# A change to a kernel

A Trainium2 kernel in raw Bass. Each change is traced through the code before it is run; then its result is given, and at the end why.

## The inputs

From the reference program:

~~~python
kernel_name = 'mk_conv_seq_d2_conv_nchw96_679cf8'
~~~

The reference program's inputs, by name, type and shape:

~~~text
x: float32 [32, 96, 56, 56]
L0_conv_conv_w: float32 [96, 1, 7, 7]
L0_conv_conv_b: float32 [96]
L0_conv_ln_g: float32 [96]
L0_conv_ln_b: float32 [96]
L0_conv_w1: float32 [96, 384]
L0_conv_b1: float32 [384]
L0_conv_w2: float32 [384, 96]
L0_conv_b2: float32 [96]
L0_conv_layer_scale: float32 [96, 1, 1]
L1_conv_conv_w: float32 [96, 1, 5, 5]
L1_conv_conv_b: float32 [96]
L1_conv_x_proj_w: float32 [14, 96]
L1_conv_dt_w: float32 [96, 6]
L1_conv_dt_b: float32 [96]
L1_conv_A_logs: float32 [96, 4]
L1_conv_Ds: float32 [96]
~~~

## The kernel

This version passes the check below. Parts that the changes do not touch are left out, as marked.

~~~python
from contextlib import ExitStack
import numpy as np
import concourse.bass as bass
from concourse import mybir
F32 = mybir.dt.float32
F32R = mybir.dt.float32r
ALU = mybir.AluOpType
ACT = mybir.ActivationFunctionType
AX_X = mybir.AxisListType.X
ds = bass.ds
IMAGES, C, H, W = 32, 96, 56, 56
L = H * W
GI = 4
GROUPS = IMAGES // GI
ROWS = 2
TOK = ROWS * W
IMG_BLK = H // ROWS
BLOCKS = GI * IMG_BLK
BLKS = 4
BT = BLKS * TOK
BANDS = L // BT
UNITS = GI * BANDS
BANK = 512
CQ = 4
# ... lines 25 to 44 left out
CB = 32
CBS = C // CB
TURNS2 = 2
TW2 = NWIN2 // TURNS2
SLOTS2 = 3
# ... lines 50 to 58 stand in the diff
LOG_EPS = float(np.log(np.float32(EPS)))
TILES = GI * C // 128
# ... lines 61 to 68 stand in the diff
    a, z = part * TW, min((part + 1) * TW, NWIN1)
    return (win[:, :, i, a:z].rearrange("p c w -> p w c"),
            ps_stage[n % 2][0:WIN1, 0:(z - a) * C].rearrange("p (w c) -> p w c", c=C))
def layer0(nc, groups, x, t1, consts, x1):
    xrow = x.rearrange("b c h w -> (b c) (h w)")
    ximg = x.rearrange("b c h w -> (b c) h w")
    with ExitStack() as ctx:
        def sb(name, shape, dt=F32):
            return ctx.enter_context(nc.sbuf_tensor(name, shape, dt))
        def pb(name):
            return ctx.enter_context(nc.psum_tensor(name, [128, BANK], F32))
        def sem(name):
            return ctx.enter_context(nc.semaphore(name))
        ident = sb("ident1", [128, 128])
# ... lines 83 to 119 left out
        prepared = sem("prepared")
# ... lines 121 to 166 left out
        PREPARED = 5
        last = groups - 1
        @block.sync
        def _(sp):
# ... lines 171 to 180 left out
            def load_image(f, i):
                sp.dma_start(xpad[:, PAD1:PAD1 + H, PAD1:PAD1 + W],
                             ximg[ds((f * GI + i) * C, C), :, :]).then_inc(xpad_ready, 16)
# ... lines 184 to 196 left out
            for dst, src in loads[1:]:
                sp.dma_start(dst, src).then_inc(consts_in, 16)
# ... lines 199 to 202 left out
            def group(g, more):
                if more:
                    sp.wait_ge(win_turned, (g + 1) * TURNS)
                    load_image(g + 1, 0)
                for q in range(QUNITS):
                    if more or q + SLOTS1 < QUNITS:
                        sp.wait_ge(conv_done, g * QUNITS + q + 1)
                        load_taps((q + SLOTS1) % QUNITS)
                for u in range(UNITS):
                    if more and (u == 0 or u % BANDS == BANDS - 1) and (u + 1) // BANDS + 1 < GI:
                        i = (u + 1) // BANDS + 1
                        sp.wait_ge(win_turned, (g + 1) * TURNS + TURNS1 * i)
                        load_image(g + 1, i)
                    sp.wait_ge(x1_done, g * UNITS + u + 1)
                    sp.dma_start(x1[ds((g * GI + u // BANDS) * C, C), (u % BANDS) * BT:(u % BANDS + 1) * BT],
                                 x1o[u % 2][:, :]).then_inc(x1_stored[u % 2], 16)
                    if u + 2 < UNITS:
                        load_xres(g, u + 2)
                    elif more:
                        load_xres(g + 1, u + 2 - UNITS)
# ... lines 223 to 226 left out
            for p in range(2):
                sp.wait_ge(x1_stored[p], 16 * (groups * UNITS // 2 + 1))
# ... lines 229 to 242 left out
            def group(g):
                rstd(g, 0)
                rstd(g, 1)
                for u in range(UNITS):
                    h_low_part(g, u)
                    for c, step in ln_at[u]:
                        if step == 4:
                            rstd(g, c)
# ... lines 251 to 373 left out
        def _(act):
            def keep_windows(f, n):
                act.wait_ge(win_turned, f * TURNS + n + 1)
                nc.scalar.activation(*window_copy(win, ps_stage, n), ACT.Copy).then_inc(win_kept_act, 1)
# ... lines 378 to 381 left out
            def hn_high_part(g, u):
                act.wait_ge(back_done, g * UNITS + u + 1)
                nc.scalar.activation(hn_high[u % 2][:, :], ps_back[u % 2][0:C, 0:BT],
                                     ACT.Copy).then_inc(hn_high_ready, 1)
            def gelu(g, u):
                if u >= 2:
                    act.wait_ge(down_done, g * UNITS + u - 1)
                for t in range(FT):
                    act.wait_ge(up_done, (g * UNITS + u) * FT + t + 1)
                    nc.scalar.activation(act_h[u % 2][:, t, :], ps_up[t][:, 0:BT], ACT.Gelu,
                                         bias=b1[:, t:t + 1]).then_inc(gelu_done, 1)
            def h_high_part(g, u, t):
                act.wait_ge(gelu_done, (g * UNITS + u) * FT + t + 1)
                nc.scalar.activation(h_high[u % 2][:, t, :], act_h[u % 2][:, t, :], ACT.Copy).then_inc(h_high_ready, 1)
            def group(g, more):
                act.preload_act_table_set("gelu_and_others")
                if more:
                    keep_windows(g + 1, 1)
                square(g, 0)
                if more:
                    keep_windows(g + 1, 3)
                square(g, 1)
                hn_high_part(g, 0)
                if more:
                    keep_windows(g + 1, 5)
                for u in range(UNITS):
                    gelu(g, u)
                    if more and u == 0:
                        keep_windows(g + 1, 7)
                    if u + 1 < UNITS:
                        hn_high_part(g, u + 1)
                    for t in range(FS):
                        h_high_part(g, u, t)
                    if more and u in TURN:
                        keep_windows(g + 1, TURN[u] + 1)
                    for c in range(2, CHUNKS):
                        if first_unit[c] - 3 == u:
                            square(g, c)
            for n in range(1, TURNS, 2):
                keep_windows(0, n)
            act.wait_ge(prepared, PREPARED)
# ... lines 423 to 427 left out
        def _(pe):
            def turn_windows(f, first, n):
                i, part = n // TURNS1, n % TURNS1
                if part == 0:
                    pe.wait_ge(xpad_ready, (f * GI + i + 1) * 16)
# ... lines 433 to 440 left out
                mm.then_inc(win_turned, 1)
            def convolve(g):
                pe.wait_ge(win_kept_dve, (g + 1) * (TURNS // 2))
                pe.wait_ge(win_kept_act, (g + 1) * (TURNS // 2))
                for q in range(QUNITS):
# ... lines 446 to 455 left out
                    mm.then_inc(conv_done, 1)
            def back(g, u):
# ... lines 458 to 463 left out
                mm.then_inc(back_done, 1)
# ... lines 465 to 476 left out
            def down(g, u):
# ... lines 478 to 490 left out
                mm.then_inc(down_done, 1)
            def group(g, more):
                convolve(g)
                if more:
                    for n in range(4):
                        turn_windows(g + 1, False, n)
                back(g, 0)
                if more:
                    for n in (4, 5):
                        turn_windows(g + 1, False, n)
                for u in range(UNITS):
                    up(g, u)
                    if more and u == 0:
                        for n in (6, 7):
                            turn_windows(g + 1, False, n)
                    if u + 1 < UNITS:
                        back(g, u + 1)
                    if more and u in TURN:
                        turn_windows(g + 1, False, TURN[u])
                        turn_windows(g + 1, False, TURN[u] + 1)
                    if u > 0:
                        down(g, u - 1)
                down(g, UNITS - 1)
# ... lines 514 to 517 left out
            for t in range(FT):
                mm = nc.tensor.matmul(ps_down[:, t:t + 1], w1[:, t * 128:(t + 1) * 128], shift[:, 0:1],
                                      start=True, stop=True)
            mm.then_inc(shift_done, 1)
            pe.wait_ge(prepared, PREPARED)
# ... lines 523 to 526 left out
def layer1(nc, groups, x1, t2, consts, out):
    x1img = x1.rearrange("r (h w) -> r h w", h=H)
    with ExitStack() as ctx:
        def sb(name, shape, dt=F32):
            return ctx.enter_context(nc.sbuf_tensor(name, shape, dt))
        def pb(name):
            return ctx.enter_context(nc.psum_tensor(name, [128, BANK], F32))
        def sem(name):
            return ctx.enter_context(nc.semaphore(name))
        ident = sb("ident2", [128, 128])
# ... lines 537 to 550 stand in the diff
        taps = [sb(f"taps2_{i}", [128, CQ, KT2, TOK]) for i in range(SLOTS2)]
        conv = sb("conv2", [TOK, IMG_BLK, GI * C])
        xs = sb("xs", [128, TILES, L])
# ... lines 554 to 576 stand in the diff
        taps_ready = [sem(f"taps2_ready{i}") for i in range(SLOTS2)]
# ... lines 578 to 582 left out
        xd_ready = sem("xd_ready")
# ... lines 584 to 589 left out
        z_step = sem("z_step")
        delta_ready = sem("delta_ready")
        dxs_ready = sem("dxs_ready")
        d_a_ready = sem("d_a_ready")
        b_ready = sem("b_ready")
        c_ready = sem("c_ready")
        clipped = sem("clipped")
        q_done = sem("q_done")
# ... lines 598 to 615 stand in the diff
        KEPT = (BANDS - 1) * STEPS
        FRONT = CBS * (GI * TURNS2 + CB // CQ)
        turns = [[("turn", cb, i, p) for i in range(GI) for p in range(TURNS2)] for cb in range(CBS)]
        units = list(turns[0])
        assert len(turns[0]) == CB // CQ
# ... lines 621 to 626 left out
        assert len(pieces) <= S - STEPS
        last_piece = {i: s for s, (i, _) in enumerate(pieces)}
# ... lines 629 to 645 stand in the diff
            return (g, b + 1) if b + 1 < BANDS else (g + 1, 0)
        @block.sync
        def _(sp):
            sp.dma_start(ident[:, :], consts["ident"]).then_inc(ident_in, 16)
# ... lines 650 to 656 stand in the diff
                if k >= SLABS:
                    sp.wait_ge(front_done, f * FRONT + turn_unit[k - SLABS] + 1)
                elif not first:
                    sp.wait_ge(front_done, (f - 1) * FRONT + turn_unit[k - SLABS] + 1)
                rows = slice(CB * (k % SLABS), CB * (k % SLABS) + CB)
# ... lines 662 to 674 left out
            for n, (load, k, _) in enumerate(loads):
                if n == SLABS:
                    for dst, src in small:
                        sp.dma_start(dst, src).then_inc(consts_in, 16)
                load(0, True, k)
            def store(g, r):
                b, t = r // TILES, r % TILES
                sp.wait_ge(y_kept, g * RUNS + r + 2)
                sp.dma_start(out.rearrange("(i c) l -> i c l", c=C)[ds(g * GI, GI), t * CB:(t + 1) * CB,
                                                                    b * BT:(b + 1) * BT],
                             y[r % 2][:, :]).then_inc(y_stored[r % 2], 16)
# ... lines 686 to 688 left out
            def group(g, ahead):
                todo = loads[SLABS:] if ahead else []
                for s in range(S):
                    if ahead == 2 and s == S - 2 * STEPS:
                        first_slabs(g + 2)
# ... lines 694 to 701 stand in the diff
            if last > 1:
                with sp.Fori(0, last - 1) as g:
                    group(g, 2)
            if last:
                group(last - 1, 1)
            group(last, 0)
            for p in range(2):
                sp.wait_ge(y_stored[p], (groups * ((RUNS + 1 - p) // 2) + 1) * 16)
        @block.gpsimd
        def _(pool):
# ... lines 712 to 774 stand in the diff
            group(last, False)
        @block.vector
        def _(dve):
            for border in (xpad[:, 0:PAD2, :], xpad[:, PAD2 + H:, :],
                           xpad[:, PAD2:PAD2 + H, 0:PAD2], xpad[:, PAD2:PAD2 + H, PAD2 + W:]):
# ... lines 780 to 786 stand in the diff
            for t in range(TILES):
                nc.vector.tensor_scalar(skip[:, t, :], ident[:, :], ds_col[:, t:t + 1], None,
                                        ALU.mult).then_inc(prepared, 1)
            dve.wait_ge(dtw_high, 1)
# ... lines 791 to 845 stand in the diff
                kind, cb, k, p = units[i]
                act.wait_ge(front_done, f * FRONT + i + 1)
                if kind == "turn":
                    src = ps_front[i % 2][0:WIN2, 0:TW2 * CB].rearrange("p (w c) -> p w c", c=CB)
                    dst = win[cb % 2][:, :, k, p * TW2:(p + 1) * TW2].rearrange("p c w -> p w c")
                else:
                    src = ps_front[i % 2][0:TOK, 0:CQ * BLOCKS].rearrange("p (c i b) -> p c i b", c=CQ, i=GI)
                    dst = conv[:, :, cb * 128:(cb + 1) * 128].rearrange("p b (i c) -> p c i b",
                                                                        i=GI)[:, k * CQ:(k + 1) * CQ, :, :]
                nc.scalar.activation(dst, src, ACT.Copy).then_inc(front_kept, 1)
            def silus(f, lo, hi):
                act.preload_act_table_set("silu_and_others")
                for r in range(lo, hi):
                    b, t = r // TILES, r % TILES
                    act.wait_ge(back_done, f * RUNS + r + 1)
                    nc.scalar.activation(xs[:, t, b * BT:(b + 1) * BT], back_banks[r % 4][:, 0:BT], ACT.Silu,
                                         bias=conv_bias[:, t:t + 1]).then_inc(xs_kept, 1)
                act.preload_act_table_set("natural_log_exp_and_others")
            def keep_xd(f, b, first=False):
# ... lines 865 to 888 stand in the diff
                    act.wait_ge(delta_ready, g * RUNS + s // N + 1)
                if not first:
                    act.wait_ge(h_done, g * S + s - DA_SLOTS + 2)
                nc.scalar.activation(d_a[s % DA_SLOTS][:, :], delta[:, t, :], ACT.Relu, bias=log_eps[:, 0:1],
                                     scale=a_neg[:, t, n:n + 1]).then_inc(clipped, 1)
# ... lines 894 to 907 stand in the diff
                for s in range(S):
                    b, j = s // STEPS, s % STEPS
                    f, fb = next_band(g, b)
                    ahead = s + DA_SLOTS - 1
                    if more or ahead < S:
# ... lines 913 to 922 stand in the diff
                        if j == XD_AT:
                            keep_xd(f, fb)
                        if j - 1 in Z_AT[b]:
                            softplus(f, fb, Z_AT[b].index(j - 1), True)
                        if j in Z_AT[b]:
                            softplus(f, fb, Z_AT[b].index(j), False)
                    if more and b + 1 == BANDS and j in silu_at:
                        silus(f, *silu_at[j])
                keep_y(g, RUNS - 1)
            act.preload_act_table_set("natural_log_exp_and_others")
            act.wait_ge(consts_in, CONSTS)
            nc.scalar.activation(a_neg[:, :, :], a_neg[:, :, :], ACT.Exp).then_inc(a_ready, 1)
            for i in range(FRONT):
                keep_front(0, i)
            act.wait_ge(prepared, PREPARED)
# ... lines 938 to 942 left out
            for s in range(DA_SLOTS - 1):
                clip_a(0, s, True)
            for s in range(DA_SLOTS - 1):
# ... lines 946 to 951 stand in the diff
            group(last, False)
        @block.tensor
        def _(pe):
            def front_waits(f, i, first=False):
# ... lines 956 to 961 stand in the diff
                    if i >= 2:
# ... lines 963 to 967 left out
            def front(i, piece):
                kind, cb, k, p = units[i]
                if kind == "turn":
                    slab = cb * GI + k
                    rows = slice(CB * (slab % SLABS), CB * (slab % SLABS) + CB)
                    pixels = xpad[rows, :, :].rearrange("p r w -> p (r w)")
                    for w in range(TW2):
                        mm = nc.tensor.transpose(ps_front[i % 2][0:WIN2, w * CB:(w + 1) * CB],
                                                 pixels[:, (p * TW2 + w) * WIN2:(p * TW2 + w + 1) * WIN2],
                                                 ident[rows, rows])
                else:
                    n = cb * (CB // CQ) + k
                    for c in range(piece * CQ // HALVES, (piece + 1) * CQ // HALVES):
                        for w in range(KT2):
                            mm = nc.tensor.matmul(
# ... lines 983 to 986 left out
                if kind == "turn" or piece == HALVES - 1:
                    mm.then_inc(front_done, 1)
            def back(f, r, first=False):
                b, t = r // TILES, r % TILES
# ... lines 991 to 999 stand in the diff
                    mm = nc.tensor.transpose(back_banks[r % 4][:, j * TOK:(j + 1) * TOK],
                                             conv[:, b * BLKS + j, t * 128:(t + 1) * 128], ident[0:TOK, 0:TOK])
                mm.then_inc(back_done, 1)
            def project(f, b, t, first=False):
# ... lines 1004 to 1038 stand in the diff
                if n == 0:
# ... lines 1040 to 1061 stand in the diff
                    elif more:
                        if j == XD_AT - 1:
                            for t in range(TILES):
                                project(f, fb, t)
                        for r in back_at.get(j, ()):
# ... lines 1067 to 1075 stand in the diff
                    front_waits(0, i, True)
                front(i, piece)
            pe.wait_ge(prepared, PREPARED)
            for r in range(RUNS):
                back(0, r, True)
# ... lines 1081 to 1089 stand in the diff
            group(last, False)
def banded(w, k):
# ... lines 1092 to 1099 left out
def lay_out(i):
    image, channel = np.divmod(np.arange(128), CB)
    def rows(a):
        a = a.reshape((TILES, CB) + a.shape[1:]).swapaxes(0, 1)
        return np.ascontiguousarray(np.tile(a, (GI,) + (1,) * (a.ndim - 1)))
# ... lines 1105 to 1111 stand in the diff
            for p in range(128):
                m, c = image[p], t * CB + channel[p]
                for n in range(N):
                    for k in range(2):
# ... lines 1116 to 1126 stand in the diff
        "ln_g": i["L0_conv_ln_g"], "ln_b": i["L0_conv_ln_b"], "ls": i["L0_conv_layer_scale"].reshape(C),
# ... lines 1128 to 1134 stand in the diff
    x1 = nc.dram_tensor("x1_dram", (IMAGES * C, L), F32, kind="Internal").ap()
    layer0(nc, groups, a["x"], a["t1"], a, x1)
    layer1(nc, groups, x1, a["t2"], a, out)
# ... lines 1138 to 1148 left out
~~~

## The check

Each version is built for the chip and then run in the instruction-level simulator with its race detector on. The run must end, and the outputs must be finite and agree with the reference within bounds. A version can fail by a data race, a semaphore race, a deadlock, NaN or inf, wrong values, a read of memory that it has not written, or a refusal by the build. The simulator fills memory that was never written with NaN and refuses most reads of bytes that still belong to an earlier tile.

## Change 1, to the kernel above

~~~diff
--- before.py
+++ after.py
@@ -50,9 +50,12 @@
 HALVES = 2
 SLABS = 3
 AHEAD = 5
-ZSTEPS = 4
-U_SLOTS = 4
-U_AHEAD = U_SLOTS - 1
+ZSTEPS = 3
+U_SLOTS = 3
+U_AHEAD = U_SLOTS
+H_SLOTS = 4
+Y_LAG = 2
+Z_SLOTS = 2
 DA_SLOTS = 4
 N, R = 4, 6
 EPS = 1e-9
@@ -61,8 +64,9 @@
 STEPS = TILES * N
 XB = 32
 DT0 = 4 * GI
+ONE = DT0 + 2 * R
 XD = N * XB
-assert GI == N and DT0 + 2 * R <= XB
+assert GI == N and ONE < XB
 assert TILES == CBS and GI * CB == 128
 def window_copy(win, ps_stage, n):
     i, part = n // TURNS1, n % TURNS1
@@ -537,14 +541,13 @@
         xproj = sb("xproj", [128, TILES, XD])
         dtw = [sb(f"dtw_{part}", [XD, TILES, 128], F32R) for part in ("high", "low")]
         sel = sb("sel", [XD, 2, 128], F32R)
-        low_rows = sb("low_rows", [XD, 1])
+        low_rows = sb("low_rows", [XD, 2])
         skip = sb("skip", [128, TILES, 128])
         ds_col = sb("ds_col", [128, TILES])
-        dt_bias = sb("dt_bias", [128, TILES])
         conv_bias = sb("conv_bias", [128, TILES])
         a_neg = sb("a_neg", [128, TILES, N])
         zeros = sb("zeros", [128, STEPS])
-        log_eps = sb("log_eps", [128, 2])
+        log_eps = sb("log_eps", [128, 1])
         q_first = sb("q_first", [128, STEPS])
         xpad = sb("x1pad", [C, H + 2 * PAD2, COLS2])
         win = [sb(f"win2_{i}", [WIN2, CB, GI, NWIN2]) for i in range(2)]
@@ -554,23 +557,23 @@
         xd = sb("xd", [XD, BT])
         high = sb("high", [XD, BT], F32R)
         parts = [sb(f"parts{i}", [XD, BT], F32R) for i in range(3)]
-        z_pos = sb("z_pos", [128, TILES, BT])
-        z_log = sb("z_log", [128, TILES, BT])
+        z_log = [sb(f"z_log{i}", [128, BT]) for i in range(Z_SLOTS)]
         delta = sb("delta", [128, TILES, BT])
         dxs = sb("dxs", [128, TILES, BT])
         d_a = [sb(f"d_a{i}", [128, BT]) for i in range(DA_SLOTS)]
         b_rows = [sb(f"b_rows{i}", [128, BT]) for i in range(N)]
         u = [sb(f"u{i}", [128, BT]) for i in range(U_SLOTS)]
-        hc = [sb(f"hc{i}", [128, BT]) for i in range(2)]
+        c_rows = [sb(f"c_rows{i}", [128, BT]) for i in range(N)]
+        h = [sb(f"h{i}", [128, BT]) for i in range(H_SLOTS)]
         q_last = sb("q_last", [128, STEPS])
         y = [sb(f"y{i}", [128, BT]) for i in range(2)]
         ps_front = [pb(f"ps_front{i}") for i in range(2)]
         ps_prep = [pb(f"ps_prep{i}") for i in range(2)]
-        ps_b = pb("ps_b")
-        ps_q = pb("ps_q")
-        h_last = ps_q[:, BT + 1:BT + 1 + STEPS]
-        ps_c = pb("ps_c")
+        ps_bc = pb("ps_bc")
+        ps_q = [pb(f"ps_q{i}") for i in range(2)]
         ps_y = pb("ps_y")
+        no_q = ps_q[0][:, BT:BT + 1]
+        h_last = ps_q[0][:, BT + 1:BT + 1 + STEPS]
         consts_in = sem("consts2_in")
         prepared = sem("prepared2")
         slab_ready = [sem(f"slab_ready{i}") for i in range(SLABS)]
@@ -598,18 +601,19 @@
         u_done = sem("u_done")
         gated = sem("gated")
         b_kept = sem("b_kept")
+        c_kept = sem("c_kept")
         h_done = sem("h_done")
         hc_done = sem("hc_done")
         q_kept = sem("q_kept")
         h_kept = sem("h_kept")
-        y_done = sem("y_done")
+        y_added = sem("y_added")
         y_kept = sem("y_kept")
         y_stored = [sem(f"y_stored{i}") for i in range(2)]
         block = ctx.enter_context(nc.Block())
         last = groups - 1
-        CONSTS = 16 * 8
+        CONSTS = 16 * 7
         BORDERS = 4
-        PREPARED = 5 + TILES + 3
+        PREPARED = 4 + TILES + 3
         S = BANDS * STEPS
         RUNS = BANDS * TILES
         B_UNITS = BANDS * N
@@ -629,17 +633,21 @@
         step_of = [s for s, (i, piece) in enumerate(pieces) if piece == 0]
         turn_unit = [units.index(("turn", k // GI, k % GI, TURNS2 - 1)) for k in range(CBS * GI)]
         conv_unit = [units.index(("conv", k // (CB // CQ), k % (CB // CQ), 0)) for k in range(QUNITS)]
-        back_at = {0: range(0, TILES), 8: range(TILES, TILES + 4), 9: range(TILES + 4, 12), 11: range(12, RUNS)}
-        silu_at = {0: (0, TILES), 9: (TILES, 12), 11: (12, RUNS)}
+        back_at = {0: range(0, TILES), 9: range(TILES, TILES + 4), 10: range(TILES + 4, 12), 11: range(12, RUNS)}
+        silu_at = {0: (0, TILES), 10: (TILES, 12), 11: (12, RUNS)}
         back_banks = ps_prep + ps_front
         PROJECT_AT = (0, 1, 2)
         XD_AT = 3
         SPLIT_AT = 4
         DELTA_AT = [(4, 6, 8)] * (BANDS - 1) + [(4, 5, 6)]
         Z_AT = [(5, 7, 9)] * (BANDS - 1) + [(5, 6, 7)]
-        SUM_AT = (7, 9, 11)
-        SPREAD_AT = (6, 7, 8, 9)
-        KEEP_B_AT = (7, 8, 9, 10)
+        SUM_AT = [(7, 9, 11)] * (BANDS - 1) + [(7, 8, 9)]
+        DXS_AT = (8, 10, 11)
+        SPREAD_B_AT, KEEP_B_AT = (6, 7, 8, 9), (7, 8, 9, 10)
+        SPREAD_C_AT, KEEP_C_AT = (10, 11), (11,)
+        SPREAD_C_NOW, KEEP_C_NOW = {0: 2, 1: 3}, {0: 1, 1: 2, 2: 3}
+        def z_bank(b, t):
+            return ps_front[0] if b == 0 and t == 2 else ps_prep[(1 + t) % 2]
         def parts_slot(b):
             return 2 if b == 0 else b % 2
         def next_band(g, b):
@@ -650,7 +658,7 @@
             small = [(xproj[:, :, :], consts["xproj"]),
                      (xs[:, 0, 0:2 * 128], consts["sel"]),
                      (xs[:, 1, 0:TILES * 128], consts["dtw"]),
-                     (ds_col[:, :], consts["ds"]), (dt_bias[:, :], consts["dt_bias"]),
+                     (ds_col[:, :], consts["ds"]),
                      (conv_bias[:, :], consts["cb2"]), (low_rows[:, :], consts["low_rows"]),
                      (a_neg[:, :, :], consts["a_logs"])]
             def load_slab(f, first, k):
@@ -694,8 +702,8 @@
                     while todo and step_of[todo[0][2]] <= s + AHEAD:
                         load, k, _ = todo.pop(0)
                         load(g + 1, False, k)
-                    if s >= N + 2 and (s - N - 2) % N == 0:
-                        store(g, (s - N - 2) // N)
+                    if s >= N + Y_LAG + 1 and (s - N - Y_LAG - 1) % N == 0:
+                        store(g, (s - N - Y_LAG - 1) // N)
                 store(g, RUNS - 1)
             if last:
                 first_slabs(1)
@@ -712,63 +720,64 @@
             nc.gpsimd.memset(zeros[:, :], 0.0).then_inc(prepared, 1)
             nc.gpsimd.memset(q_first[:, :], float(np.float32(1) / np.float32(EPS))).then_inc(prepared, 1)
             nc.gpsimd.memset(log_eps[:, 0:1], -LOG_EPS).then_inc(prepared, 1)
-            nc.gpsimd.memset(log_eps[:, 1:2], LOG_EPS).then_inc(prepared, 1)
             pool.sem_inc(y_stored[0], 16)
             pool.sem_inc(y_stored[1], 16)
             pool.sem_inc(y_kept, 1)
             pool.sem_inc(h_done, 1)
             pool.sem_inc(gated, 1)
+            pool.sem_inc(hc_done, N)
+            pool.sem_inc(y_added, H_SLOTS)
             pool.wait_ge(prepared, PREPARED)
-            def add(o, a, b):
-                return nc.gpsimd.tensor_tensor(o, a, b, ALU.add)
             def split(f, b):
                 pool.wait_ge(xd_ready, (f * BANDS + b + 1) * 2)
                 nc.gpsimd.tensor_tensor(parts[parts_slot(b)][:, :], xd[:, :], high[:, :],
                                         ALU.subtract).then_inc(parts_ready, 1)
-            def sum_delta(f, b, t, first=False):
-                pool.wait_ge(z_step, (f * RUNS + b * TILES + t + 1) * ZSTEPS)
+            def times_x(f, b, t, first=False):
+                pool.wait_ge(delta_ready, f * RUNS + b * TILES + t + 1)
                 if not first:
-                    pool.wait_ge(d_a_ready, (f * BANDS + b - 1) * STEPS + (t + 1) * N)
                     pool.wait_ge(u_done, (f * BANDS + b - 1) * STEPS + (t + 1) * N)
-                add(delta[:, t, :], z_pos[:, t, :], z_log[:, t, :]).then_inc(delta_ready, 1)
-            def times_x(f, b, t):
-                pool.wait_ge(delta_ready, f * RUNS + b * TILES + t + 1)
                 nc.gpsimd.tensor_tensor(dxs[:, t, :], delta[:, t, :], xs[:, t, b * BT:(b + 1) * BT],
                                         ALU.mult).then_inc(dxs_ready, 1)
-            def times_b(g, s):
+            def times_b(g, s, first=False):
                 b, t, n = s // STEPS, s % STEPS // N, s % N
                 if t == 0:
                     pool.wait_ge(b_kept, g * B_UNITS + b * N + n + 1)
-                if U_SLOTS <= s < U_SLOTS + KEPT:
-                    pool.wait_ge(h_kept, g * KEPT + s - U_SLOTS + 1)
                 if n == 0:
                     pool.wait_ge(dxs_ready, g * RUNS + s // N + 1)
+                if not first:
+                    pool.wait_ge(gated, g * S + s - U_SLOTS + 2)
                 nc.gpsimd.tensor_tensor(u[s % U_SLOTS][:, :], dxs[:, t, :], b_rows[n][:, :],
                                         ALU.mult).then_inc(u_done, 1)
+            def times_c(g, s):
+                b, t, n = s // STEPS, s % STEPS // N, s % N
+                if t == 0:
+                    pool.wait_ge(c_kept, g * B_UNITS + b * N + n + 1)
+                pool.wait_ge(h_done, g * S + s + 2)
+                if b + 1 < BANDS:
+                    pool.wait_ge(h_kept, g * KEPT + s + 1)
+                nc.gpsimd.tensor_tensor(h[s % H_SLOTS][:, :], h[s % H_SLOTS][:, :], c_rows[n][:, :],
+                                        ALU.mult).then_inc(hc_done, 1)
             def group(g, more):
                 for s in range(S):
                     b, j = s // STEPS, s % STEPS
                     f, fb = next_band(g, b)
                     prepare = more or b + 1 < BANDS
+                    if s > 0:
+                        times_c(g, s - 1)
                     if prepare and j == SPLIT_AT:
                         split(f, fb)
-                    if prepare and j in SUM_AT:
-                        sum_delta(f, fb, SUM_AT.index(j))
-                    if prepare and j - 1 in SUM_AT:
-                        times_x(f, fb, SUM_AT.index(j - 1))
-                    pool.wait_ge(h_done, g * S + s + 2)
+                    if prepare and j in DXS_AT:
+                        times_x(f, fb, DXS_AT.index(j))
                     if s + U_AHEAD < S:
                         times_b(g, s + U_AHEAD)
                     elif more:
                         times_b(g + 1, s + U_AHEAD - S)
-                    if prepare and j == STEPS - 1:
-                        times_x(f, fb, TILES - 1)
+                times_c(g, S - 1)
             split(0, 0)
             for t in range(TILES):
-                sum_delta(0, 0, t, True)
-                times_x(0, 0, t)
+                times_x(0, 0, t, True)
             for s in range(U_AHEAD):
-                times_b(0, s)
+                times_b(0, s, True)
             if last:
                 with pool.Fori(0, last) as g:
                     group(g, True)
@@ -780,7 +789,7 @@
                 nc.vector.memset(border, 0.0).then_inc(xpad_zero, 1)
             dve.wait_ge(consts_in, CONSTS)
             staged = xs[:, 1, 0:TILES * 128].rearrange("p (t q) -> p t q", t=TILES)
-            nc.vector.memset(ps_q[:, BT:BT + 1], 0.0).then_inc(prepared, 1)
+            nc.vector.memset(no_q, 0.0).then_inc(prepared, 1)
             nc.vector.tensor_copy(sel[:, :, :].rearrange("p k q -> p (k q)"),
                                   xs[:, 0, 0:2 * 128]).then_inc(prepared, 1)
             nc.vector.tensor_copy(dtw[0][:, :, :], staged).then_inc(dtw_high, 1)
@@ -791,55 +800,72 @@
             nc.vector.tensor_tensor(dtw[1][:, :, :], staged, dtw[0][:, :, :], ALU.subtract).then_inc(prepared, 1)
             dve.wait_ge(a_ready, 1)
             nc.vector.tensor_scalar(a_neg[:, :, :], a_neg[:, :, :], -1.0, None, ALU.mult).then_inc(prepared, 1)
+            def sum_delta(f, b, t, first=False):
+                n = f * RUNS + b * TILES + t + 1
+                dve.wait_ge(z_step, n * ZSTEPS)
+                if not first:
+                    dve.wait_ge(d_a_ready, (f * BANDS + b - 1) * STEPS + (t + 1) * N)
+                    dve.wait_ge(dxs_ready, n - TILES)
+                nc.vector.scalar_tensor_tensor(delta[:, t, :], z_bank(b, t)[:, 0:BT], 0.0, z_log[t % Z_SLOTS][:, :],
+                                               ALU.max, ALU.add).then_inc(delta_ready, 1)
             def scan_q(g, s):
                 b, j = s // STEPS, s % STEPS
                 dve.wait_ge(d_a_ready, g * S + s + 1)
-                dve.wait_ge(gated, g * S + s + 1)
-                if s > 0:
-                    dve.wait_ge(q_kept, g * KEPT + min(s, KEPT))
+                dve.wait_ge(h_done, g * S + max(s, 1))
+                if s > 1:
+                    dve.wait_ge(q_kept, g * KEPT + min(s - 1, KEPT))
                 first = q_first[:, 0:1] if b == 0 else q_last[:, j:j + 1]
-                nc.vector.tensor_tensor_scan(ps_q[:, 0:BT], d_a[s % DA_SLOTS][:, :],
-                                             ps_q[:, BT:BT + 1].broadcast_to([128, BT]), first,
+                nc.vector.tensor_tensor_scan(ps_q[s % 2][:, 0:BT], d_a[s % DA_SLOTS][:, :],
+                                             no_q.broadcast_to([128, BT]), first,
                                              ALU.mult, ALU.add).then_inc(q_done, 1)
-            def gate(g, s):
-                dve.wait_ge(q_done, g * S + s + 1)
-                dve.wait_ge(u_done, g * S + s + 1)
-                nc.vector.scalar_tensor_tensor(u[s % U_SLOTS][:, :], ps_q[:, 0:BT], 1.0, u[s % U_SLOTS][:, :],
-                                               ALU.min, ALU.mult).then_inc(gated, 1)
-            def keep_q(s):
+            def keep_q(g, s):
                 b, j = s // STEPS, s % STEPS
                 if b + 1 < BANDS:
-                    nc.vector.tensor_copy(q_last[:, j:j + 1], ps_q[:, BT - 1:BT]).then_inc(q_kept, 1)
+                    dve.wait_ge(q_done, g * S + s + 1)
+                    nc.vector.tensor_copy(q_last[:, j:j + 1], ps_q[s % 2][:, BT - 1:BT]).then_inc(q_kept, 1)
+            def gate(g, s):
+                b = s // STEPS
+                dve.wait_ge(q_done, g * S + s + 1)
+                if b + 1 < BANDS:
+                    dve.wait_ge(q_kept, g * KEPT + s + 1)
+                dve.wait_ge(u_done, g * S + s + 1)
+                nc.vector.scalar_tensor_tensor(ps_q[s % 2][:, 0:BT], ps_q[s % 2][:, 0:BT], 1.0, u[s % U_SLOTS][:, :],
+                                               ALU.min, ALU.mult).then_inc(gated, 1)
+            def scan_h(g, s):
+                b, j = s // STEPS, s % STEPS
+                dve.wait_ge(gated, g * S + s + 2)
+                dve.wait_ge(y_added, g * S + s + 1)
+                first = zeros[:, 0:1]
+                if b > 0:
+                    dve.wait_ge(h_kept, g * KEPT + s - STEPS + 1)
+                    first = h_last[:, j:j + 1]
+                nc.vector.tensor_tensor_scan(h[s % H_SLOTS][:, :], d_a[s % DA_SLOTS][:, :], ps_q[s % 2][:, 0:BT], first,
+                                             ALU.mult, ALU.add).then_inc(h_done, 1)
             def keep_h(g, s):
                 b, j = s // STEPS, s % STEPS
                 if b + 1 < BANDS:
                     dve.wait_ge(h_done, g * S + s + 2)
-                    nc.vector.tensor_copy(h_last[:, j:j + 1], u[s % U_SLOTS][:, BT - 1:BT]).then_inc(h_kept, 1)
-            def scan_h(g, s):
-                b, j = s // STEPS, s % STEPS
-                dve.wait_ge(gated, g * S + s + 2)
-                first = zeros[:, 0:1]
-                if b > 0:
-                    dve.wait_ge(h_kept, g * KEPT + s - STEPS + 1)
-                    first = h_last[:, j:j + 1]
-                nc.vector.tensor_tensor_scan(u[s % U_SLOTS][:, :], d_a[s % DA_SLOTS][:, :], u[s % U_SLOTS][:, :], first,
-                                             ALU.mult, ALU.add).then_inc(h_done, 1)
-            def times_c(g, s):
-                dve.wait_ge(h_done, g * S + s + 2)
-                dve.wait_ge(c_ready, g * S + s + 1)
-                nc.vector.tensor_tensor(hc[s % 2][:, :], u[s % U_SLOTS][:, :], ps_c[:, 0:BT], ALU.mult).then_inc(hc_done, 1)
-            with dve.Fori(0, groups) as g:
+                    nc.vector.tensor_copy(h_last[:, j:j + 1], h[s % H_SLOTS][:, BT - 1:BT]).then_inc(h_kept, 1)
+            def group(g, more):
                 scan_q(g, 0)
                 for s in range(S):
+                    b, j = s // STEPS, s % STEPS
+                    f, fb = next_band(g, b)
+                    keep_q(g, s)
                     gate(g, s)
-                    keep_q(s)
                     if s > 0:
                         keep_h(g, s - 1)
-                        times_c(g, s - 1)
+                    if (more or b + 1 < BANDS) and j in SUM_AT[b]:
+                        sum_delta(f, fb, SUM_AT[b].index(j))
                     if s + 1 < S:
                         scan_q(g, s + 1)
                     scan_h(g, s)
-                times_c(g, S - 1)
+            for t in range(TILES):
+                sum_delta(0, 0, t, True)
+            if last:
+                with dve.Fori(0, last) as g:
+                    group(g, True)
+            group(last, False)
         @block.scalar
         def _(act):
             def keep_front(f, i):
@@ -865,24 +891,25 @@
                 act.wait_ge(xd_done, f * BANDS + b + 1)
                 if not first:
                     act.wait_ge(parts_ready, f * BANDS + b)
-                nc.scalar.activation(xd[:, :], ps_prep[0][:, 0:BT], ACT.Copy).then_inc(xd_ready, 1)
+                nc.scalar.activation(xd[:, :], ps_prep[0][:, 0:BT], ACT.Identity,
+                                     bias=low_rows[:, 1:2]).then_inc(xd_ready, 1)
                 nc.scalar.activation(high[:, :], ps_prep[0][:, 0:BT], ACT.Identity,
                                      scale=low_rows[:, 0:1]).then_inc(xd_ready, 1)
             def softplus(f, b, t, late, first=False):
                 n = (f * RUNS + b * TILES + t) * ZSTEPS
-                bias = dt_bias[:, t:t + 1]
+                z = z_log[t % Z_SLOTS][:, :]
                 if late:
-                    act.wait_ge(z_step, n + 3)
-                    nc.scalar.activation(z_log[:, t, :], z_log[:, t, :], ACT.Ln, bias=1.0).then_inc(z_step, 1)
+                    act.wait_ge(z_step, n + 2)
+                    nc.scalar.activation(z, z, ACT.Ln, bias=1.0).then_inc(z_step, 1)
                     return
                 act.wait_ge(z_done, f * RUNS + b * TILES + t + 1)
-                if not first:
-                    act.wait_ge(delta_ready, f * RUNS + (b - 1) * TILES + t + 1)
-                src = ps_prep[(1 + t) % 2][:, 0:BT]
-                nc.scalar.activation(z_log[:, t, :], src, ACT.Abs, bias=bias).then_inc(z_step, 1)
-                nc.scalar.activation(z_pos[:, t, :], src, ACT.Relu, bias=bias).then_inc(z_step, 1)
-                act.wait_ge(z_step, n + 2)
-                nc.scalar.activation(z_log[:, t, :], z_log[:, t, :], ACT.Exp, scale=-1.0).then_inc(z_step, 1)
+                if t >= Z_SLOTS:
+                    act.wait_ge(delta_ready, f * RUNS + b * TILES + t - Z_SLOTS + 1)
+                elif not first:
+                    act.wait_ge(delta_ready, f * RUNS + b * TILES)
+                nc.scalar.activation(z, z_bank(b, t)[:, 0:BT], ACT.Abs).then_inc(z_step, 1)
+                act.wait_ge(z_step, n + 1)
+                nc.scalar.activation(z, z, ACT.Exp, scale=-1.0).then_inc(z_step, 1)
             def clip_a(g, s, first=False):
                 b, t, n = s % S // STEPS, s % STEPS // N, s % N
                 if n == 0:
@@ -894,14 +921,19 @@
             def exp_a(g, s):
                 act.wait_ge(clipped, g * S + s + 1)
                 nc.scalar.activation(d_a[s % DA_SLOTS][:, :], d_a[s % DA_SLOTS][:, :], ACT.Exp,
-                                     bias=log_eps[:, 1:2]).then_inc(d_a_ready, 1)
+                                     bias=LOG_EPS).then_inc(d_a_ready, 1)
             def keep_b(f, b, n, first=False):
                 act.wait_ge(b_ready, f * B_UNITS + b * N + n + 1)
                 if not first:
                     act.wait_ge(u_done, f * S + b * STEPS - N + n + 1)
-                nc.scalar.activation(b_rows[n][:, :], ps_b[:, 0:BT], ACT.Copy).then_inc(b_kept, 1)
+                nc.scalar.activation(b_rows[n][:, :], ps_bc[:, 0:BT], ACT.Copy).then_inc(b_kept, 1)
+            def keep_c(f, b, n, first=False):
+                act.wait_ge(c_ready, f * B_UNITS + b * N + n + 1)
+                if not first:
+                    act.wait_ge(hc_done, f * S + b * STEPS + n + 1)
+                nc.scalar.activation(c_rows[n][:, :], ps_bc[:, 0:BT], ACT.Copy).then_inc(c_kept, 1)
             def keep_y(g, r):
-                act.wait_ge(y_done, g * RUNS + r + 1)
+                act.wait_ge(y_added, g * S + (r + 1) * N + H_SLOTS)
                 act.wait_ge(y_stored[r % 2], (g * ((RUNS + 1 - r % 2) // 2) + r // 2 + 1) * 16)
                 nc.scalar.activation(y[r % 2][:, :], ps_y[:, 0:BT], ACT.Copy).then_inc(y_kept, 1)
             def group(g, more):
@@ -913,10 +945,14 @@
                         clip_a(g, ahead)
                     if more and s - 1 in last_piece.values():
                         keep_front(g + 1, pieces[s - 1][0])
-                    if s >= N + 1 and (s - N - 1) % N == 0:
-                        keep_y(g, (s - N - 1) // N)
+                    if s >= N + Y_LAG and (s - N - Y_LAG) % N == 0:
+                        keep_y(g, (s - N - Y_LAG) // N)
                     if (more or b + 1 < BANDS) and j in KEEP_B_AT:
                         keep_b(f, fb, KEEP_B_AT.index(j))
+                    if (more or b + 1 < BANDS) and j in KEEP_C_AT:
+                        keep_c(f, fb, KEEP_C_AT.index(j))
+                    if j in KEEP_C_NOW:
+                        keep_c(g, b, KEEP_C_NOW[j])
                     if more or ahead < S:
                         exp_a(g, ahead)
                     if more or b + 1 < BANDS:
@@ -946,6 +982,7 @@
                 exp_a(0, s)
             for n in range(N):
                 keep_b(0, 0, n, True)
+            keep_c(0, 0, 0, True)
             if last:
                 with act.Fori(0, last) as g:
                     group(g, True)
@@ -956,6 +993,7 @@
                 kind, cb, k, p = units[i]
                 if i < 2 and not first:
                     pe.wait_ge(xs_kept, f * RUNS)
+                    pe.wait_ge(delta_ready, (f - 1) * RUNS + TILES)
                 if kind == "turn":
                     slab = cb * GI + k
                     pe.wait_ge(slab_ready[slab % SLABS], (f * (CBS * GI // SLABS) + slab // SLABS + 1) * 16)
@@ -991,9 +1029,9 @@
                 if r == 0:
                     pe.wait_ge(front_kept, (f + 1) * FRONT)
                 if r == 0 and not first:
-                    pe.wait_ge(z_step, (f * RUNS - 1) * ZSTEPS + 2)
-                if r in (4, 5) and not first:
-                    pe.wait_ge(z_step, (f * RUNS + r - 3) * ZSTEPS + 2)
+                    pe.wait_ge(delta_ready, f * RUNS)
+                if r == TILES and not first:
+                    pe.wait_ge(delta_ready, f * RUNS + TILES)
                 if r >= 4:
                     pe.wait_ge(xs_kept, f * RUNS + r - 3)
                 for j in range(BLKS):
@@ -1004,35 +1042,41 @@
                 if t == 0 and b < 2:
                     pe.wait_ge(xs_kept, f * RUNS + (RUNS if b or first else TILES))
                 if t == 0 and b > 0:
-                    pe.wait_ge(z_step, (f * RUNS + (b - 1) * TILES + 1) * ZSTEPS + 2)
+                    pe.wait_ge(delta_ready, f * RUNS + (b - 1) * TILES + 2)
                 mm = nc.tensor.matmul(ps_prep[0][:, 0:BT], xproj[:, t, :], xs[:, t, b * BT:(b + 1) * BT],
                                       start=(t == 0), stop=(t == TILES - 1))
                 if t == TILES - 1:
                     mm.then_inc(xd_done, 1)
-            def delta_rows(f, b, t):
+            def delta_rows(f, b, t, first=False):
                 if t == 0:
                     pe.wait_ge(parts_ready, f * BANDS + b + 1)
-                else:
-                    pe.wait_ge(z_step, (f * RUNS + b * TILES + t - 1) * ZSTEPS + 2)
-                bank = ps_prep[(1 + t) % 2]
+                    if not first:
+                        pe.wait_ge(delta_ready, f * RUNS + b * TILES)
+                if t == 2 and b > 0:
+                    pe.wait_ge(delta_ready, f * RUNS + b * TILES + 1)
+                bank = z_bank(b, t)
                 for part in range(2):
                     mm = nc.tensor.matmul(bank[:, 0:BT], dtw[part][:, t, :], parts[parts_slot(b)][:, :],
                                           start=(part == 0), stop=(part == 1))
                 mm.then_inc(z_done, 1)
-            def spread(bank, which, b, n):
+            def spread(which, b, n):
                 rows = slice(n * XB, (n + 1) * XB)
-                return nc.tensor.matmul(bank[:, 0:BT], sel[rows, which, :], parts[parts_slot(b)][rows, :],
+                return nc.tensor.matmul(ps_bc[:, 0:BT], sel[rows, which, :], parts[parts_slot(b)][rows, :],
                                         start=True, stop=True)
             def spread_b(f, b, n, first=False):
                 if n == 0:
                     pe.wait_ge(parts_ready, f * BANDS + b + 1)
-                if not first:
+                    if not first:
+                        pe.wait_ge(c_kept, (f * BANDS + b) * N)
+                else:
                     pe.wait_ge(b_kept, f * B_UNITS + b * N + n)
-                spread(ps_b, 0, b, n).then_inc(b_ready, 1)
-            def spread_c(g, s):
-                b, n = s // STEPS, s % N
-                pe.wait_ge(hc_done, g * S + s)
-                spread(ps_c, 1, b, n).then_inc(c_ready, 1)
+                spread(0, b, n).then_inc(b_ready, 1)
+            def spread_c(f, b, n):
+                if n == 0:
+                    pe.wait_ge(b_kept, f * B_UNITS + (b + 1) * N)
+                else:
+                    pe.wait_ge(c_kept, f * B_UNITS + b * N + n)
+                spread(1, b, n).then_inc(c_ready, 1)
             def add_y(g, s):
                 b, t, n = s // STEPS, s % STEPS // N, s % N
                 r = b * TILES + t
@@ -1040,22 +1084,21 @@
                     pe.wait_ge(y_kept, g * RUNS + r + 1)
                     nc.tensor.matmul(ps_y[:, 0:BT], skip[:, t, :], xs[:, t, b * BT:(b + 1) * BT],
                                      start=True, stop=False)
-                pe.wait_ge(hc_done, g * S + s + 1)
-                mm = nc.tensor.matmul(ps_y[:, 0:BT], ident[:, :], hc[s % 2][:, :],
-                                      start=False, stop=(n == N - 1))
-                if n == N - 1:
-                    mm.then_inc(y_done, 1)
+                pe.wait_ge(hc_done, g * S + s + 1 + N)
+                nc.tensor.matmul(ps_y[:, 0:BT], ident[:, :], h[s % H_SLOTS][:, :],
+                                 start=False, stop=(n == N - 1)).then_inc(y_added, 1)
             def group(g, more):
                 for s in range(S):
                     b, j = s // STEPS, s % STEPS
                     f, fb = next_band(g, b)
                     if more and s < len(pieces) and pieces[s][1] == 0:
                         front_waits(g + 1, pieces[s][0])
-                    spread_c(g, s)
+                    if s >= Y_LAG:
+                        add_y(g, s - Y_LAG)
+                    if j in SPREAD_C_NOW:
+                        spread_c(g, b, SPREAD_C_NOW[j])
                     if more and s < len(pieces):
                         front(*pieces[s])
-                    if s > 0:
-                        add_y(g, s - 1)
                     if b + 1 < BANDS:
                         if j in PROJECT_AT:
                             project(f, fb, PROJECT_AT.index(j))
@@ -1067,9 +1110,12 @@
                             back(f, r)
                     if (more or b + 1 < BANDS) and j in DELTA_AT[b]:
                         delta_rows(f, fb, DELTA_AT[b].index(j))
-                    if (more or b + 1 < BANDS) and j in SPREAD_AT:
-                        spread_b(f, fb, SPREAD_AT.index(j))
-                add_y(g, S - 1)
+                    if (more or b + 1 < BANDS) and j in SPREAD_B_AT:
+                        spread_b(f, fb, SPREAD_B_AT.index(j))
+                    if (more or b + 1 < BANDS) and j in SPREAD_C_AT:
+                        spread_c(f, fb, SPREAD_C_AT.index(j))
+                for s in range(S - Y_LAG, S):
+                    add_y(g, s)
             pe.wait_ge(ident_in, 16)
             for i, piece in pieces:
                 if piece == 0:
@@ -1081,9 +1127,11 @@
             for t in range(TILES):
                 project(0, 0, t, True)
             for t in range(TILES):
-                delta_rows(0, 0, t)
+                delta_rows(0, 0, t, True)
             for n in range(N):
-                spread_b(0, 0, n, n == 0)
+                spread_b(0, 0, n, True)
+            for n in range(2):
+                spread_c(0, 0, n)
             if last:
                 with pe.Fori(0, last) as g:
                     group(g, True)
@@ -1105,7 +1153,8 @@
     xproj = np.zeros((128, TILES, XD), np.float32)
     dtw = np.zeros((XD, TILES, 128), np.float32)
     sel = np.zeros((XD, 2, 128), np.float32)
-    low_rows = np.zeros((XD, 1), np.float32)
+    low_rows = np.zeros((XD, 2), np.float32)
+    low_rows[ONE, 1] = 1
     weights = i["L1_conv_x_proj_w"]
     for part in range(2):
         for t in range(TILES):
@@ -1116,11 +1165,12 @@
                         row = n * XB + (2 * part + k) * GI + m
                         xproj[p, t, row] = weights[R + k * N + n, c]
                         sel[row, k, p] = 1
-                        low_rows[row] = part
+                        low_rows[row, 0] = part
                 dts = m * XB + DT0 + part * R
                 xproj[p, t, dts:dts + R] = weights[:R, c]
                 dtw[dts:dts + R, t, p] = i["L1_conv_dt_w"][c]
-                low_rows[dts:dts + R] = part
+                low_rows[dts:dts + R, 0] = part
+                dtw[ONE, t, p] = i["L1_conv_dt_b"][c]
     return {
         "x": i["x"], "t1": banded(i["L0_conv_conv_w"][:, 0], K1), "ident": np.eye(128, dtype=np.float32),
         "w1": i["L0_conv_w1"], "w2": i["L0_conv_w2"], "b1": np.ascontiguousarray(i["L0_conv_b1"].reshape(FT, 128).T), "b2": i["L0_conv_b2"],
@@ -1128,7 +1178,7 @@
         "cb1": i["L0_conv_conv_b"],
         "t2": banded(i["L1_conv_conv_w"][:, 0], K2),
         "xproj": xproj, "dtw": dtw.reshape(XD, -1), "sel": sel.reshape(XD, -1), "low_rows": low_rows,
-        "ds": rows(i["L1_conv_Ds"]), "dt_bias": rows(i["L1_conv_dt_b"]), "cb2": rows(i["L1_conv_conv_b"]),
+        "ds": rows(i["L1_conv_Ds"]), "cb2": rows(i["L1_conv_conv_b"]),
         "a_logs": rows(i["L1_conv_A_logs"]),
     }
 def program(nc, groups, a, out):
~~~

### Trace

1. Hunks, in order.
 - Constants: ZSTEPS 4→3, U_SLOTS 4→3, new H_SLOTS=4, Y_LAG=2, Z_SLOTS=2, row ONE=16+12=28.
 - SBUF: `z_pos`, `dt_bias` and `hc` go; `z_log` becomes two slots; `c_rows[4]` and `h[4]` are new; `low_rows` gets 2 columns, `log_eps` 1.
 - PSUM: `ps_b`/`ps_c` merge into `ps_bc`; `ps_q` becomes two banks, with `no_q` and `h_last` in bank 0's tail.
 - Semaphores: `c_kept` and `y_added` are new, `y_done` goes. CONSTS is 112, PREPARED 10.
 - Schedules, `z_bank`, and store at s≥7.
 - Pool: loses the delta sum, gains `times_c` in place on `h`.
 - DVE: gains `sum_delta`, gates in PSUM, scans into `h`.
 - ACT: `keep_xd` bias, a shorter softplus, `keep_c`, `exp_a` with an immediate bias.
 - PE: new waits, `spread_c` once per band and n, `add_y` lag 2. Layout: the ONE row.

2. Constants and geometry. L=3136, BT=448, BANDS=7, STEPS=12, S=84, RUNS=21, KEPT=72. Seven entries remain in `small`: 7·16=112. `prepared`: 3 Pool memsets, `no_q`, `sel`, 3 skips, low `dtw`, `a_neg` = 10. PSUM banks: 2+2+1+2+1=8. `h_last` ends at column 461 of 512. SBUF growth per partition is −5376 (z_pos) −1792 (z_log) −1792 (u) +7168 (c_rows) +3584 (h over hc) = 1792 bytes, less a few for constants. WIN2/NWIN2/KT2 are in left-out lines, so the total cannot be formed.

3. Bias through row 28. `xd` row 28 is 0 + `low_rows[ONE,1]`=1. `high` there is 0, because `low_rows[ONE,0]` stays 0, so `parts` is 1. `dtw[ONE,t,p]` is the bias, split into high and low like the weights. Does the row collide? Spread rows within a block are 0–15, dt rows 16–27, so 28 is free and `sel[28]` is 0. Softplus is max(z,0)+ln(1+exp(−|z|)); `sum_delta` computes `ALU.max` with 0.0, then adds `z_log`. The values agree.

4. q banks. `scan_q(s)` writes `ps_q[s%2]`, last read by `scan_h(s-2)`. `h_done` starts at 1, so `scan_h(k)` leaves gS+k+2; the needed value is gS+s and the wait is `g * S + max(s, 1)`. At s=0 and 1 the value gS+1 means the previous group's last scan is complete. `gate` overwrites column BT-1 in place, and `keep_q` reads it: `dve.wait_ge(q_kept, g * KEPT + s + 1)` closes that. Only DVE touches these banks. `gate` has one PSUM tensor (`ps_q`) and one SBUF tensor; `scan_h` has `d_a` in SBUF and `ps_q`, with `h_last` a pointer scalar. The Trainium skill's PSUM page allows one PSUM tensor input per VectorE instruction and does not count pointer scalars. Outputs are fp32, so the narrow-write hazard is absent.

5. h slots. `scan_h(s)` waits y_added ≥ gS+s+1. It starts at 4 and `add_y(k)` leaves gS+k+5, so this is add_y(s−4). `times_c` waits `h_done` gS+s+2 and, below band 6, `h_kept` gKEPT+s+1, so the last column is saved before being multiplied by C. `hc_done` starts at 4, and `add_y` waits gS+s+5, which is times_c(s). Could the initial increments be confused with real ones? Pool issues its `sem_inc` lines before any `times_c`, and PE increments `y_added` only after a wait on `hc_done` that `times_c` must satisfy.

6. u slots. `times_b(s)` waits gated gS+s−1, left by gate(s−3), three slots apart. Pool at iteration s issues times_b(s+3) after gate(s), which needs u(s), issued three iterations earlier. No loop arises. `times_x` t=0,1,2 at j=8,10,11 wait for times_b steps 3,7,11, issued at j=0,4,8. Next-band step 12 is issued at j=9, after t=0's `times_x`.

7. ps_bc. Spreads of B at PE j=6..9, kept at ACT 7..10; C n=0 at j=10, kept at 11; n=1 at 11, kept at the next j=0; n=2,3 at j=0,1, kept at 1,2. Each write waits for the previous keep, and the next B n=0 waits `c_kept` (f·BANDS+b)·N. `keep_c` n waits hc_done base+n+1, which is times_c of the old band's step 8+n, the last reader of `c_rows[n]`. In the prologue, `keep_c(0,0,0,True)` releases `spread_c(0,0,1)`; the first loop keeps 1..3 meet values 2..4, which the initial 4 gives.

8. z banks. t=0 is in ps_prep[1], t=1 in ps_prep[0], t=2 in ps_prep[1], or in ps_front[0] for band 0. For b>0, t=2 waits for t=0's sum. `project` waits delta_ready (b−1)·3+2, freeing ps_prep[0]; `delta_rows` t=0 waits for all earlier sums. In band 6, back r=3 waits delta_ready f·21+3, so r=6 cannot overwrite ps_front[0] early. Fronts i<2 wait `(f - 1) * RUNS + TILES`. ACT's Abs and DVE's sum share a bank, ordered by `z_step` n·3. No unordered bank use appears.

9. z_log and the prologue. Softplus t=2 waits delta_ready for t=0. Would a prologue with all early calls first deadlock? The lines are left out, but the old early call for t=1 waited z_step 4+2=6, reachable only after t=0's fourth increment in its late call. The passing version therefore interleaves them.

10. Deadlock, ordinary band. PE j=8 waits DVE's sum at j=7, which needs ACT's late call at j=6, from PE j=4. DVE 11 ← ACT late at 10 ← early at 9 ← PE 8. ACT at s needs scan_h(s−1), hence add_y(s−5), issued at PE s−3. `add_y(4r)` at PE 4r+2 waits keep_y(r−1) at ACT 4r+2, which needs add_y(4r−1) from PE 4r+1.

11. Band 6. ACT early t=2 at j=7 waits DVE's sum at j=7, which uses ACT's late call at j=6. PE back r=3 at j=9 waits DVE sum t=2 at j=9, with ACT's late call at j=8. `d_a_ready` through step 11 comes from ACT j=8. Silus 3–11 at the end of ACT j=10 interleave with PE backs 7–11; `keep_b(3)` precedes them and its spread is at PE j=9. `keep_y(19)` at ACT j=10 needs add_y(79), PE j=9. All advance. The trailing `times_c(S-1)` and two `add_y` close the group; stores r=0..19 run at s=7..83, then r=20.

12. xs reuse with lag 2. Silu r=20 overwrites band 6, tile 2, which `add_y(80)` reads at PE j=10. Back r=20 is issued at PE j=11; the Trainium skill's TensorE page says matmuls start and complete in program order, so `back_done` orders the silu after that read.

13. `exp_a` has `bias=LOG_EPS`, a float in place of an SBUF column. The ScalarE page allows immediate scale and bias; `bias=1.0` in the Ln call is a printed float bias. Whether the builder takes any float is not settled by printed lines; `clip_a` keeps its column, which `memset(log_eps[:, 0:1], ...)` still writes.

14. Forecast. No fault follows from the printed code. The riskiest access is Pool's in-place product on `h`, closed by `h_kept`, `h_done` and DVE's `y_added` wait. Residual doubt is the float bias and the unseen SBUF total, both build matters. A pass is expected.

Verdict before the run: it passes the check (chance of passing: 75 in 100).

### Result

The version passed the check. It also gave the right result on a Trainium2 chip.

## Why change 1 passed

A near version failed with a data race:

~~~text
PsumBankConflict: PSUM bank conflict (core 0): PE WRITE(ps_front0) and the earlier DVE READ(ps_front0) both use PSUM bank 0, partitions 0-31, and nothing orders them: the earlier instruction is DVE instruction #1886 and engine PE is only synchronized with DVE instructions through #1884.
[cut]
~~~

From that version to this one:

~~~diff
--- before.py
+++ after.py
@@ -994,4 +994,5 @@
                 if i < 2 and not first:
                     pe.wait_ge(xs_kept, f * RUNS)
+                    pe.wait_ge(delta_ready, (f - 1) * RUNS + TILES)
                 if kind == "turn":
                     slab = cb * GI + k
~~~

The easiest place to break is `z_bank`, which puts band 0, tile 2 in `ps_front[0]`. DVE's `sum_delta` now reads that bank, and PE's next-group unit 0 writes it (`ps_front[i % 2]`). The line that orders them is `pe.wait_ge(delta_ready, (f - 1) * RUNS + TILES)`.

The near version lacks only that line. What remained, `pe.wait_ge(xs_kept, f * RUNS)`, waits for ACT's silus, not DVE's sum.

The message does not name the loop trip. The likely pair is the prologue's `sum_delta(0, 0, 2, True)` and group 0's unit 0 with f=1, where the new wait asks for 3. `clip_a` and softplus t=2 make ACT wait only for the first sum, and PE's wait on `b_kept` passes that on. Three consecutive sums then fit #1884 known and #1886 read, if waits carry no number of their own. In later groups PE has already waited in `back` at `r == TILES` for `f * RUNS + TILES`, so the trip out of the prologue is the exposed one.

The rule comes from the message (same bank, same partitions, nothing orders them). The PSUM page of the Trainium skill agrees: such a collision on trn2 raises `PSUM_COLLISION` and can corrupt reads. The near version on a chip: not run.

The trace in hindsight. The forecast was right. Step 8 decided it: it quotes `(f - 1) * RUNS + TILES` as the front wait that guards `ps_front[0]`, though it does not single out the trip out of the prologue, the only one that needs that wait. Step 9 rested on left-out prologue lines, inferred from the old wait of 4+2=6; step 2 left the SBUF total unformed; step 13 left the float `bias=LOG_EPS` open. The build and run settle that the space suffices, the float bias is accepted and the prologue ends; the chip run gave the right result too.

To carry over. When a change lends a PSUM bank to a new reader on another engine, check every later writer of that bank for a wait on that reader, and check the path from prologue to first loop trip separately, since waits skipped by `first` flags may be the ones that protect later trips.
